# A change to a kernel

A Trainium2 kernel in raw Bass for eight cores. Each change is traced through the code before it is run; then its result is given, and at the end why.

## The inputs

From the reference program:

~~~python
kernel_name = 'mk_recurrent_d1_jaxref_2048_cb9241'
def setup_inputs(seed: int = 0):
    np.random.seed(seed)
    _w = jnp.asarray
    def _L0_attn_setup():
        import jax, jax.numpy as jnp
        import numpy as np
        B, L, DM, H, N = (4, 4096, 2048, 32, 128)
        HD = DM // H
        key = jax.random.key(seed)
        ks = jax.random.split(key, 6)
        x = jax.random.normal(ks[0], (B, L, DM), dtype=jnp.float32)
        Wx = jax.random.normal(ks[1], (DM, 2 * N + H), dtype=jnp.float32) * 0.02
        Wg = jax.random.normal(ks[2], (DM, DM), dtype=jnp.float32) * 0.02
        bg = jnp.zeros((DM,), dtype=jnp.float32)
        Wo = jax.random.normal(ks[3], (DM, DM), dtype=jnp.float32) * 0.02
        A = -1.0 + 0.1 * jax.random.normal(ks[4], (H, N), dtype=jnp.float32)
        Dp = jnp.ones((H,), dtype=jnp.float32)
        return {'x': x, 'Wx': Wx, 'Wg': Wg, 'bg': bg, 'Wo': Wo, 'A': A, 'Dp': Dp}
    _L0_attn_in = _L0_attn_setup()
    def _L0_ffn_setup():
        import jax, jax.numpy as jnp
        import numpy as np
        DIM = 2048
        INNER = 8192
        EPS_RMS = 1e-06
        EPS_Q = 1e-05
        def simple_rms_norm(x, dim):
            rms = jnp.sqrt(jnp.mean(x * x, axis=-1, keepdims=True) + EPS_RMS)
            return x / rms * dim ** (-0.5)
        def activation_quant(x):
            scale = 127.0 / jnp.clip(jnp.max(jnp.abs(x), axis=-1, keepdims=True), EPS_Q)
            return jnp.clip(jnp.round(x * scale), -128, 127) / scale
        def weight_quant(w):
            return jnp.sign(w) * jnp.mean(jnp.abs(w))
        def bit_linear(x, w, b, dim_in):
            x_norm = simple_rms_norm(x, dim_in)
            x_q = activation_quant(x_norm)
            w_q = weight_quant(w)
            return jnp.einsum('bsd,od->bso', x_q, w_q) + b
        key = jax.random.key(seed)
        k1, k2, k3, k4, k5 = jax.random.split(key, 5)
        bound1 = 1.0 / np.sqrt(DIM)
        bound2 = 1.0 / np.sqrt(INNER)
        return {'x': jax.random.normal(k1, (4, 2048, DIM), dtype=jnp.float32), 'w1': jax.random.uniform(k2, (INNER, DIM), jnp.float32, -bound1, bound1), 'b1': jax.random.uniform(k3, (INNER,), jnp.float32, -bound1, bound1), 'w2': jax.random.uniform(k4, (DIM, INNER), jnp.float32, -bound2, bound2), 'b2': jax.random.uniform(k5, (DIM,), jnp.float32, -bound2, bound2)}
    _L0_ffn_in = _L0_ffn_setup()
    _d = {
        "L0_attn_x": _L0_attn_in["x"],
        "L0_attn_Wx": _L0_attn_in["Wx"],
        "L0_attn_Wg": _L0_attn_in["Wg"],
        "L0_attn_bg": _L0_attn_in["bg"],
        "L0_attn_Wo": _L0_attn_in["Wo"],
        "L0_attn_A": _L0_attn_in["A"],
        "L0_attn_Dp": _L0_attn_in["Dp"],
        "L0_ffn_w1": _L0_ffn_in["w1"],
        "L0_ffn_b1": _L0_ffn_in["b1"],
        "L0_ffn_w2": _L0_ffn_in["w2"],
        "L0_ffn_b2": _L0_ffn_in["b2"],
    }
    _x0 = _d["L0_attn_x"]
    _d["L0_attn_x"] = jax.random.normal(jax.random.fold_in(jax.random.key(seed), 1), (4, 2048, 2048), dtype=_x0.dtype)
    del _x0
    return _d
~~~

## The kernel

This version passes the check below. Parts that the changes do not touch are left out, as marked.

~~~python
import numpy as np
import ml_dtypes
from contextlib import ExitStack
import concourse.bass as bass
import concourse.mybir as mybir
from concourse.bass_utils import run_bass_kernel_spmd
F32 = mybir.dt.float32
BF16 = mybir.dt.bfloat16
I32 = mybir.dt.int32
AF = mybir.ActivationFunctionType
ALU = mybir.AluOpType
AX = mybir.AxisListType
B_, T, D = 4, 2048, 2048
H, N, HD = 32, 128, 64
INNER = 8192
TOWN = 1024
NCORES = 8
SQD = float(np.sqrt(D))
MAGIC = 12582912.0
def build_program():
    nc = bass.Bass("TRN2", target_bir_lowering=False)
    def dram(name, shape, dt, kind="ExternalInput"):
        return nc.dram_tensor(name, shape, dt, kind=kind).ap()
# ... lines 24 to 33 left out
    w2_hbm = dram("w2blk", [64, 128, 2048], F32)
# ... lines 35 to 44 left out
    EARLY = [[(0, 0)], [(0, 1)], [(1, 0), (1, 1), (0, 2)], [(1, 2), (0, 3), (1, 3)],
             [(2, 0), (2, 1), (0, 4), (1, 4)], [(2, 2), (2, 3), (0, 5), (1, 5)],
             [(2, 4), (2, 5), (0, 6), (1, 6)], [(2, 6), (0, 7), (1, 7), (2, 7)]]
    NE = sum(len(tile) for tile in EARLY)
    GROUPS = [g for tile in EARLY for g in tile] + [(ib, t) for ib in range(3, 16) for t in range(8)]
    BLOCK_END = [max(n for n, g in enumerate(GROUPS) if g[0] == ib) + 1 for ib in range(16)]
    def early_groups(L):
        first = sum(len(g) for g in EARLY[:L])
        return range(first, first + len(EARLY[L]))
    def sign_of(n):
        return 4 * (n // 8 + 1) + (n % 8) // 2 if n % 2 == 0 and n // 8 < 15 else None
    def resum_of(n):
        return (n - 65) // 4 if n >= 65 and n % 4 == 1 else None
    def own_turn(n):
        return n - 32 if 32 <= n < 40 else None
    def other_factors_of(n):
        if n in (32, 36):
            return 8 + (n - 32) // 4
        return 10 + (n - 44) // 2 if 44 <= n < 56 and n % 2 == 0 else None
    def other_turn(n):
        return 8 + (n - 41) // 2 if 41 <= n < 56 and n % 2 else None
    def turn_of(n):
        return own_turn(n) if own_turn(n) is not None else other_turn(n)
    def proj_step(n):
        return n - 56 if 56 <= n < 60 else None
    U0 = 61
    def unit_of(n):
        return n - U0 if U0 <= n < U0 + 64 else None
    def weigh_of(n):
        return (n - U0 - 4) // 2 if n >= U0 + 4 and (n - U0) % 2 == 0 else None
    def ysum_of(n):
        return (n - U0 - 6) // 2 if n >= U0 + 6 and (n - U0) % 2 == 0 else None
# ... lines 77 to 87 left out
    ORDER2 = []
# ... lines 89 to 92 left out
    SIGNS2 = [sum(s for _, s, _ in ORDER2[:i + 1]) for i in range(len(ORDER2))]
    SUMS2 = [sum(a for _, _, a in ORDER2[:i + 1]) for i in range(len(ORDER2))]
    PLACE2 = {q: i for i, (q, sign, _) in enumerate(ORDER2) if sign}
    LAST_SUM = max(i for i in range(len(ORDER2)) if ORDER2[i][2])
    def sums_upto(q):
        return [i for i in range(PLACE2[q] + 1) if ORDER2[i][2]]
    def f2_tile_end(db, t):
        return 8 * (16 * db + 15) + t + 1 if db < 3 else 8 * 60 + 4 * (t + 1)
    with ExitStack() as ctx:
        base = nc.sbuf_base
        base = (base + 31) // 32 * 32
        def sb(name, at, cols, dt):
            return nc.alloc_sbuf_tensor_at(name, [128, cols], dt, offset=base + at)
        KB = 1024
        ls = sb("ls", 0, 48, F32)
        magic = sb("magic", 192, 1, F32)
        qsm = sb("qsm", 256, 128, F32)
        eyeb = sb("eyeb_t", 768, 128, BF16)
        At = sb("At_t", 1024, 32, F32)
        Dpc = sb("Dpc_t", 1152, 16, F32)
# ... lines 113 to 117 left out
        onesf = sb("onesf", 2688, 128, F32)
        hs = sb("hs", 3200, 24, F32)
        maskc = sb("maskc_t", 3328, 1, F32)
        pexp = sb("pexp", 3360, 2, F32)
# ... lines 122 to 142 left out
        d_t = [sb(f"d{i}", (134 + 4 * i) * KB, TOWN, F32) for i in range(6)]
        a_t = [sb("a0", 158 * KB, TOWN, F32), sb("a1", 162 * KB, TOWN, F32), sb("a2", 190 * KB, TOWN, F32)]
        yhl = sb("yhl", 194 * KB, TOWN, BF16)
        WgB = [sb("WgB0", 196 * KB, 2048, BF16), sb("WgB1", 201 * KB, 2048, BF16), sb("WgB2", 190 * KB, 2048, BF16)]
        gt = sb("gt", 134 * KB, TOWN, F32)
        sf = sb("sf", 138 * KB, TOWN, F32)
        yfB = sb("yfB", 158 * KB, 16 * TOWN, BF16)
        b1B = sb("b1B_t", 6 * KB, INNER, F32)
        row = sb("row", 102 * KB, INNER, F32)
        k2c = [sb(f"k2c{i}", (134 + 2 * i) * KB, 1024, BF16) for i in range(2)]
        sev = [sb("sev0", 138 * KB, 512, F32), sb("sev1", 140 * KB, 512, F32), sb("sev2", 4 * KB, 512, F32)]
        WoB = [sb("WoB0", 142 * KB, 16 * 512, BF16), sb("WoB1", 190 * KB, 16 * 512, BF16)]
        k2T = ([sb(f"k2T{i}", (38 + 16 * i) * KB, INNER, BF16) for i in range(4)]
               + [sb("k2T4", 158 * KB, INNER, BF16), sb("k2T5", 174 * KB, INNER, BF16),
                  sb("k2T6", 142 * KB, INNER, BF16), sb("k2T7", 190 * KB, INNER, BF16)])
        w2f = [sb(f"w2f{i}", (6 + 8 * i) * KB, 2048, F32) for i in range(3)]
        sg2 = [sb(f"sg2_{i}", at * KB, 2048, BF16) for i, at in enumerate((30, 34, 102, 106))]
        b2B = [sb(f"b2B{i}", (118 + 2 * i) * KB, 512, F32) for i in range(2)]
        al2B = sb("al2B", 3584, 128, F32)
        zb8 = [sb(f"zb8_{i}", (126 + 2 * i) * KB, 512, F32) for i in range(8)]
        zb = [sb(f"zb{i}", at * KB, 512, F32) for i, at in enumerate((110, 112, 114, 116, 122, 124))]
        sin = [sb(f"sin{i}", (126 + 2 * i) * KB, 512, F32) for i in range(4)]
        xin = [sb(f"xin{i}", (134 + 2 * i) * KB, 512, F32) for i in range(4)]
        sin8 = [sb(f"sin8_{i}", (6 + 2 * i) * KB, 512, F32) for i in range(8)]
        xin8 = [sb(f"xin8_{i}", (22 + 2 * i) * KB, 512, F32) for i in range(4)]
        pm = ctx.enter_context(nc.psum_tensor("pm", [128, 4096], F32))
        pmb = pm.bitcast(BF16)
        def S(name):
            return ctx.enter_context(nc.semaphore(name))
# ... lines 172 to 175 left out
        st, pw_done = S("ln_stat"), S("pw_done")
        magic_set, q1a_done = S("magic_set"), S("q1a_done")
        bn_done, pin_done, nb_done, mm_done = S("bn_done"), S("pin_done"), S("nb_done"), S("mm_done")
        xn_done, v_done, k1_done = S("xn_done"), S("v_done"), S("k1_done")
# ... lines 180 to 184 left out
        s1_out = [S(f"s1_out{i}") for i in range(4)]
        al_v, al_p = S("al_dve"), S("al_pe")
        wx_in, sel_in = S("wx_in"), S("sel_in")
        pB_done, pE_done, pC_done = S("pB_done"), S("pE_done"), S("pC_done")
        eB_set, e_set, hi_set, lo_set, C_set = S("eB_set"), S("e_set"), S("hi_set"), S("lo_set"), S("C_set")
        pu_done, dm_done, ln_done, ex_done, dd_done = S("pu_done"), S("dm_done"), S("ln_done"), S("ex_done"), S("dd_done")
        sc_done, yp_done, py_done = S("sc_done"), S("yp_done"), S("py_done")
        yhi_set, ylo_set = S("yhi_set"), S("ylo_set")
        wg_in = [S(f"wg_in{i}") for i in range(3)]
        pg_done, pyb_done, gt_done, sf_done, yf_done = S("pg_done"), S("pyb_done"), S("gt_done"), S("sf_done"), S("yf_done")
        b1_in = S("b1_in")
        row_in = [S(f"row_in{i}") for i in range(4)]
        z_done, ge_done, sq2_done, mx_done = S("z_done"), S("ge_done"), S("sq2_done"), S("mx_done")
        hst, pw2_done = S("row_stat"), S("pw2_done")
        q1_done, q2_done, tp_done, tev_done = S("q1_done"), S("q2_done"), S("tp_done"), S("tev_done")
        wo_in = [S(f"wo_in{i}") for i in range(2)]
        wo_done, sev_done = S("wo_done"), S("sev_done")
        s_out = [S(f"s_out{i}") for i in range(3)]
        w2_in, w2p_in = [S(f"w2_in{i}") for i in range(3)], [S(f"w2p_in{i}") for i in range(3)]
        sgn2, abs2, f2_done = S("sgn2"), S("abs2"), S("f2_done")
        ev2_dve, ev2_act = S("ev2_dve"), S("ev2_act")
        S2_out = [S(f"S2_out{i}") for i in range(8)]
        al2_v, al2_out, al2_in = S("al2_dve"), S("al2_out"), S("al2_in")
        b2_in = [S(f"b2_in{i}") for i in range(2)]
# ... lines 209 to 215 left out
        def bank(b):
            return pm[:, b * 512:(b + 1) * 512]
        def bank_bf(b):
            return pmb[:, b * 1024:(b + 1) * 1024]
        def w2_ready(i):
            first = PLACE2[48]
            if i < first:
                return w2_in[i % 3], 16 * (i // 3 + 1)
            return w2p_in[i % 3], 16 * ((i - first) // 3 + 1)
        def s_place(v):
            return sin[v % 4] if v < 24 else sin8[v - 24]
        def x_place(v):
            return xin[v % 4] if v < 24 else xin8[v - 24] if v < 28 else xin[v - 28]
        def s_ready(v):
            return (s_in[v % 4], 16 * (v // 4 + 1)) if v < 24 else (s8_in[v - 24], 16)
        def x_ready(v):
            return (xf_in[v % 4], 16 * (v // 4 + 1)) if v < 24 else (x8_in[v - 24], 16)
        def gate_banks(c):
            return pm[:, 3072:4096] if c % 2 else pm[:, 0:1024]
        def spread_banks(c):
            return pm[:, 2048:3072] if c % 2 else pm[:, 1024:2048]
        def sl_of(ib):
            return sl[ib] if ib < 4 else sl[ib % 2]
        def xl_ready(L):
            if L < 3:
                return xh_in[L], 16
            if L < 8:
                return xo_in[L % 3], 16 * (L // 3)
            return x_in[L % 2], 16 * ((L - 8) // 2 + 1)
        def x_tile(L):
            return xo[L % 3] if L < 8 else xt[L % 2]
        def normed_tile(L):
            return xno[L] if L < 8 else xnb[L % 2]
        def w1_ready(i):
            return w1_in[i % 3], 16 * (i // 3 + 1)
        def wo_of(t):
            return range((0, 10, 18, 25, 32)[min(t, 4)], (10, 18, 25, 32, 32)[min(t, 4)])
        def wo_bank(u):
            return bank((0, 1, 2, 3, 6, 7)[u % 6])
        def by_chunks(dst, i, half):
            return dst.rearrange("p (k t) -> p k t", k=16)[:, 8 * half:8 * half + 8, i * 128:(i + 1) * 128]
        def src_bank(b):
            return bank_bf(b).rearrange("p (k t) -> p k t", k=8)
        @block.sync
        def _(e):
            for i, (q, sign, summed) in enumerate(ORDER1):
                if i < 2:
                    e.dma_start(out=xo[i][:], in_=x_hbm[TOWN + i * 128:TOWN + (i + 1) * 128, :]).then_inc(xh_in[i], 16)
# ... lines 264 to 270 left out
                        e.wait_ge(resum1, RESUMS1[i - 3])
                e.dma_start(out=w1f[i % 3][:], in_=w1_hbm[q]).then_inc(w1_in[i % 3], 16)
            e.wait_ge(f1_done, 128)
            for i in range(4):
                e.wait_ge(s1_out[i], 16 * 32)
            e.dma_start(out=b1B[:], in_=b1B_hbm).then_inc(b1_in, 16)
            e.wait_ge(sgn1, 64)
            e.wait_ge(abs1, 48)
            e.wait_ge(resum1, 16)
            for t in range(8):
                for c in range(4):
                    if t >= 1:
                        e.wait_ge(q2_done, 8 * (t - 1) + 2 * c + 2)
                    e.dma_start(out=row[:, c * 2048:(c + 1) * 2048].rearrange("p (b i) -> p b i", b=4),
                                in_=S1_hbm[t, 4 * c:4 * c + 4].rearrange("b p i -> p b i")).then_inc(row_in[c], 16)
            e.wait_ge(z_done, 32)
            def b2_load(db):
                e.dma_start(out=b2B[db % 2][:], in_=b2B_hbm[:, db * 512:(db + 1) * 512]).then_inc(b2_in[db % 2], 16)
            def final_loads(v):
                db, t = v // 8, v % 8
                if v in (8, 16):
                    e.wait_ge(fz_done, v)
                    b2_load(db + 1)
                if v == 0:
                    for i in range(8):
                        e.wait_ge(S2_out[i], 16 * 3)
                if db < 3:
                    if v >= 6:
                        e.wait_ge(o_out[v % 6], 16 * (v // 6))
                    e.dma_start(out=zb[v % 6][:], in_=S2_hbm[v]).then_inc(z_in[v % 6], 16)
                    if v >= 4:
                        e.wait_ge(ms_done, v - 3)
                elif v == 24:
                    e.wait_ge(sgn2, 64)
                e.dma_start(out=s_place(v)[:], in_=s_hbm[v]).then_inc(s_ready(v)[0], 16)
                if 4 <= v < 24:
                    e.wait_ge(ax_done, v - 3)
                if v == 28:
                    e.wait_ge(ax_done, 24)
                e.dma_start(out=x_place(v)[:],
                            in_=x_hbm[TOWN + t * 128:TOWN + (t + 1) * 128, db * 512:(db + 1) * 512]
                            ).then_inc(x_ready(v)[0], 16)
            def store_out(v):
                e.wait_ge(ax_done, v + 1)
                e.dma_start(out=out_hbm[(v % 8) * 128:(v % 8 + 1) * 128, (v // 8) * 512:(v // 8 + 1) * 512],
                            in_=zb[v % 6][:]).then_inc(o_out[v % 6], 16)
            for i in range(PLACE2[48]):
                if i >= 3:
                    e.wait_ge(sgn2, SIGNS2[i - 3])
                    e.wait_ge(abs2, SUMS2[i - 3])
                e.dma_start(out=w2f[i % 3][:], in_=w2_hbm[ORDER2[i][0]]).then_inc(w2_in[i % 3], 16)
                if i == 8:
                    e.wait_ge(q2_done, 64)
                    for j in range(3):
                        e.wait_ge(s_out[j], 16 * (11, 11, 10)[j])
                    b2_load(0)
                    b2_load(1)
            for v in range(32):
                final_loads(v)
                if v >= 3:
                    store_out(v - 3)
            for v in range(29, 32):
# ... lines 333 to 336 left out
        def _(e):
            for dst, src in ((eyeb, eyeb_hbm), (At, At_hbm), (Dpc, Dpc_hbm), (bgc, bgc_hbm), (onehot, onehot_hbm)):
                e.dma_start(out=dst[:], in_=src).then_inc(const_in, 16)
            e.dma_start(out=maskc[:64], in_=maskc_hbm).then_inc(const_in, 16)
            def sign1(q):
                ib, i = q // 4, PLACE1[q]
                if q % 4 == 0 and ib >= 4:
                    e.wait_ge(f1_done, BLOCK_END[ib - 4 if ib < 6 else ib - 2])
                e.wait_ge(*w1_ready(i))
                e.activation(out=sl_of(ib)[:, (q % 4) * 2048:(q % 4 + 1) * 2048], in_=w1f[i % 3][:],
                             func=AF.Sign).then_inc(sgn1, 1)
            def resum(q):
                i = REPLACE1[q]
                e.wait_ge(*w1_ready(i))
                e.activation(out=w1f[i % 3][:], in_=w1f[i % 3][:], func=AF.Abs,
                             accum_out=aw1[:, q:q + 1]).then_inc(resum1, 1)
            def store1(n):
                ib, t = GROUPS[n]
                e.wait_ge((ev1_dve, ev1_act)[n % 2], n // 2 + 1)
                e.dma_start(out=S1_hbm[t, ib], in_=ev1[n % 4][:]).then_inc(s1_out[n % 4], 16)
            def evict1(n):
                if n % 2:
                    e.wait_ge(f1_done, n + 1)
                    if n >= 4:
                        e.wait_ge(s1_out[n % 4], 16 * (n // 4))
                    e.activation(out=ev1[n % 4][:], in_=bank(n % 4), func=AF.Copy).then_inc(ev1_act, 1)
                    store1(n - 1)
                    store1(n)
            def normed(L):
                o = 24 * (L % 2)
                e.wait_ge(nb_done, L + 1)
                if L >= 10:
                    e.wait_ge(tr_done, 2 * (L - 1))
                elif L >= 8:
                    e.wait_ge(v_done, 8)
                    e.wait_ge(xn_done, 8)
                e.activation(out=normed_tile(L)[:], in_=x_tile(L)[:], func=AF.Identity, scale=ls[:, o + 10:o + 11],
                             bias=ls[:, o + 12:o + 13]).then_inc(xn_done, 1)
            def evict_xn(L):
                if L == 0:
                    e.wait_ge(f1_done, max(BLOCK_END[2:4]))
                if L == 8:
                    e.wait_ge(tr_done, 16)
                e.wait_ge(tr_done, 2 * L + 1)
                e.activation(out=by_chunks(xnT_ow if L < 8 else xnT_ot, L % 8, 0), in_=src_bank(4),
                             func=AF.Copy).then_inc(evx_a, 1)
            for q in range(3):
                sign1(q)
            for L in range(8):
# ... lines 386 to 393 left out
                for half in range(2):
                    e.wait_ge(trk_done, 2 * L + half + 1)
                    e.activation(out=by_chunks(k1T, L, half), in_=src_bank(6 + half), func=AF.Copy).then_inc(evk, 1)
            for n in early_groups(7):
                evict1(n)
            def project(p):
# ... lines 400 to 402 left out
                if p == 0:
                    e.wait_ge(xn_done, 16)
                e.activation(out=eB[:, c0:c0 + 512], in_=bank(6), func=AF.Exp).then_inc(eB_set, 1)
                e.wait_ge(pE_done, p + 1)
                if p >= 1:
                    e.wait_ge(lo_set, p)
                if idx < 2:
                    e.activation(out=etmp[:64], in_=bank(7)[:64], func=AF.Exp, bias=maskc[:64, 0:1]).then_inc(e_set, 1)
                else:
                    e.activation(out=etmp[:64], in_=bank(7)[:64], func=AF.Exp).then_inc(e_set, 1)
            def unit(r):
                h, d, a = r // 2, d_t[r % 6], a_t[r % 3]
                e.wait_ge(dm_done, r + 1)
                e.activation(out=d[:], in_=d[:], func=AF.Ln, bias=1.0).then_inc(ln_done, 1)
                e.wait_ge(ln_done, r + 1)
                if r >= 3:
                    e.wait_ge(sc_done, r - 2)
                e.activation(out=a[:], in_=d[:], func=AF.Exp, scale=At[:, h:h + 1]).then_inc(ex_done, 1)
                e.wait_ge(ex_done, r + 1)
                e.activation(out=d[:], in_=d[:], func=AF.Square).then_inc(dd_done, 1)
            for n in range(NE, 128):
                L, p, r = other_factors_of(n), proj_step(n), unit_of(n)
# ... lines 425 to 439 left out
            for c in range(16):
                e.wait_ge(pg_done, c + 1)
                if c >= 1:
                    e.wait_ge(yf_done, c)
                e.activation(out=gt[:], in_=gate_banks(c), func=AF.Sigmoid, bias=bgc[:, c:c + 1]).then_inc(gt_done, 1)
            def wo_evict(u):
                e.wait_ge(wo_done, u + 1)
                if u >= 3:
                    e.wait_ge(s_out[u % 3], 16 * (u // 3))
                e.activation(out=sev[u % 3][:], in_=wo_bank(u), func=AF.Copy).then_inc(sev_done, 1)
                e.wait_ge(sev_done, u + 1)
                e.dma_start(out=s_hbm[u], in_=sev[u % 3][:]).then_inc(s_out[u % 3], 16)
            for t in range(8):
                us = list(wo_of(t))
                for c in range(4):
                    n = 4 * t + c
                    rc = row[:, c * 2048:(c + 1) * 2048]
                    e.wait_ge(z_done, n + 1)
                    e.activation(out=rc, in_=rc, func=AF.Gelu).then_inc(ge_done, 1)
                for c in range(4):
                    n = 4 * t + c
                    e.wait_ge(ge_done, n + 1)
                    if n >= 1:
                        e.wait_ge(sq2_done, n)
                    if c == 0 and t >= 1:
                        e.wait_ge(hst, 6 * t)
                    if c == 0 and t == 4:
                        e.wait_ge(wo_done, 32)
                    e.activation(out=k2T[t][:, 0:2048], in_=row[:, c * 2048:(c + 1) * 2048], func=AF.Square,
                                 accum_out=hs[:, c:c + 1]).then_inc(sq2_done, 1)
                if t == 7:
                    for q in range(2):
                        e.wait_ge(w2_in[q], 16)
                        e.activation(out=sg2[q][:], in_=w2f[q][:], func=AF.Sign).then_inc(sgn2, 1)
                for u in us:
                    wo_evict(u)
                if t >= 4:
                    e.wait_ge(hst, 6 * t + 6)
                    e.wait_ge(mx_done, 4 * t + 4)
                    if t == 4:
                        e.wait_ge(magic_set, 1)
                    for c in (1, 3):
                        rc = row[:, c * 2048:(c + 1) * 2048]
                        e.wait_ge(sq2_done, 4 * t + 4)
                        e.activation(out=rc, in_=rc, func=AF.Identity, scale=hs[:, 13:14],
                                     bias=magic[:, 0:1]).then_inc(q1a_done, 1)
                for p in range(8):
                    n = 8 * t + p
                    e.wait_ge(tp_done, n + 1)
                    e.activation(out=k2T[t][:, p * 1024:(p + 1) * 1024], in_=bank_bf(4 + n % 2), func=AF.Copy).then_inc(tev_done, 1)
            def silu(v):
                e.wait_ge(fz_done, v + 1)
                e.activation(out=zb[v % 6][:], in_=zb[v % 6][:], func=AF.Silu).then_inc(si_done, 1)
            for db in range(4):
                for q in range(16 * db + 3, min(64, 16 * db + 19)) if db else range(2, 19):
                    i = PLACE2[q]
                    e.wait_ge(*w2_ready(i))
                    if q < 4:
                        e.wait_ge(q2_done, 64)
                    else:
                        e.wait_ge(f2_done, 8 * (q - 3))
                    e.activation(out=sg2[q % 4][:], in_=w2f[i % 3][:], func=AF.Sign).then_inc(sgn2, 1)
                    if q >= 53:
                        for v in (2 * (q - 53), 2 * (q - 53) + 1):
                            silu(v)
                if db < 3:
                    for t in range(1, 8, 2):
                        v = 8 * db + t
# ... lines 508 to 510 left out
                        else:
                            for i in range(2):
                                e.wait_ge(s_out[i], 16 * 11)
                        e.activation(out=zb8[v % 8][:], in_=bank(t), func=AF.Copy).then_inc(ev2_act, 1)
            for v in range(22, 32):
                silu(v)
        @block.vector
        def _(e):
            ns = 0
            e.memset(onesf[:], 1.0).then_inc(ones_set, 1)
            def abs_sum1(q):
                i = PLACE1[q]
                e.wait_ge(*w1_ready(i))
                e.reduce_sum(out=aw1[:, q:q + 1], in_=w1f[i % 3][:], axis=AX.X, apply_absolute_value=True).then_inc(abs1, 1)
            def evict1(n):
                if n % 2 == 0:
                    e.wait_ge(f1_done, n + 1)
                    if n >= 4:
                        e.wait_ge(s1_out[n % 4], 16 * (n // 4))
                    e.tensor_copy(ev1[n % 4][:], bank(n % 4)).then_inc(ev1_dve, 1)
            def evict_xn(L):
                e.wait_ge(tr_done, 2 * L + 2)
                if L == 0:
                    e.wait_ge(f1_done, max(BLOCK_END[2:4]))
                e.tensor_copy(by_chunks(xnT_ow if L < 8 else xnT_ot, L % 8, 1), src_bank(5)).then_inc(evx_d, 1)
            def moments(L):
                o = 24 * (L % 2)
                e.wait_ge(*xl_ready(L))
                for j in range(4):
                    e.bn_stats(out=bnb[:, 6 * j:6 * j + 6], in_=x_tile(L)[:, j * 512:(j + 1) * 512]).then_inc(bn_done, 1)
                e.wait_ge(bn_done, 5 * L + 4)
                if L >= 2:
                    e.wait_ge(xn_done, L - 1)
                e.bn_aggr(out=ls[:, o + 4:o + 6], in_=bnb[:]).then_inc(bn_done, 1)
                e.wait_ge(bn_done, 5 * L + 5)
            for L in range(8):
                o = 24 * (L % 2)
                def c_(i, w=1):
                    return ls[:, o + i:o + i + w]
                def evict_early(halves):
                    ev = [n for n in early_groups(L - 1) if n % 2 == 0] if L else []
                    for n in ev[:1] if halves == 0 else ev[1:]:
                        evict1(n)
# ... lines 554 to 561 left out
                evict_early(0)
                e.tensor_reduce(out=c_(3), in_=x_tile(L)[:], axis=AX.X, op=ALU.min).then_inc(mm_done, 1)
                e.wait_ge(mm_done, 2 * L + 2)
                e.tensor_sub(c_(13), c_(4), c_(3)).then_inc(st, 1)
# ... lines 566 to 585 left out
                e.tensor_scalar(out=k1b[L % 2][:], in0=vq[:], scalar1=MAGIC, scalar2=MAGIC, op0=ALU.add,
                                op1=ALU.subtract).then_inc(k1_done, 1)
                evict_early(1)
            for n in early_groups(7):
                evict1(n)
            def other_factors(L):
                o = 24 * (L % 2)
                moments(L)
                e.tensor_scalar(out=ls[:, o + 7:o + 8], in0=ls[:, o + 5:o + 6], scalar1=1e-5, scalar2=None,
                                op0=ALU.add).then_inc(pin_done, 1)
            def other_bias(L):
                o = 24 * (L % 2)
                e.wait_ge(pw_done, L + 1)
                e.scalar_tensor_tensor(out=ls[:, o + 12:o + 13], in0=ls[:, o + 4:o + 5], scalar=-1.0,
                                       in1=ls[:, o + 10:o + 11], op0=ALU.mult, op1=ALU.mult).then_inc(nb_done, 1)
            def project(p):
                idx = (2, 3, 0, 1)[p]
                c0 = idx * 512
                e.wait_ge(e_set, p + 1)
                e.tensor_copy(ehl[:64, c0:c0 + 512], etmp[:64]).then_inc(hi_set, 1)
                e.wait_ge(hi_set, p + 1)
                e.tensor_sub(ehl[32:64, c0:c0 + 512], etmp[32:64], ehl[32:64, c0:c0 + 512]).then_inc(lo_set, 1)
                if idx >= 2:
                    e.wait_ge(pC_done, p + 1)
                    e.tensor_copy(Cfm[:, p * 512:(p + 1) * 512], bank(6)).then_inc(C_set, 1)
# ... lines 611 to 622 left out
            def scan(r):
                d = d_t[r % 6]
                e.wait_ge(ex_done, r + 1)
                e.wait_ge(dd_done, r + 1)
                if r % 2:
                    e.wait_ge(sc_done, r)
                e.tensor_tensor_scan(out=d[:], data0=a_t[r % 3][:], data1=d[:],
                                     initial=d_t[(r - 1) % 6][:, TOWN - 1:TOWN] if r % 2 else 0.0,
                                     op0=ALU.mult, op1=ALU.add).then_inc(sc_done, 1)
            def weigh(h):
                e.wait_ge(sc_done, 2 * h + 2)
                if h == 0:
                    e.wait_ge(C_set, 2)
                d = d_t[(2 * h + 1) % 6]
                e.tensor_mul(d[:], d[:], Cfm[:]).then_inc(yp_done, 1)
# ... lines 638 to 658 left out
            e.wait_ge(resum1, 16)
            e.reduce_sum(out=alphas[:, 82:83], in_=aw1[:, 0:64], axis=AX.X).then_inc(al_v, 1)
            e.wait_ge(py_done, 32)
            e.tensor_copy(yhl[:64], pm[:64, 3072:4096]).then_inc(yhi_set, 1)
# ... lines 663 to 674 left out
            e.tensor_scalar(out=a1col[:, 0:8], in0=qsm[:, 64:72], scalar1=bank(4)[:, 0:1],
                            scalar2=1.0 / (127.0 * INNER * D * SQD), op0=ALU.mult, op1=ALU.mult).then_inc(al_v, 1)
            e.wait_ge(al_v, 2)
            e.wait_ge(b1_in, 16)
            for t in range(8):
                for c in range(4):
                    rc = row[:, c * 2048:(c + 1) * 2048]
                    e.wait_ge(row_in[c], 16 * (t + 1))
                    e.scalar_tensor_tensor(out=rc, in0=rc, scalar=a1col[:, t:t + 1], in1=b1B[:, c * 2048:(c + 1) * 2048],
                                           op0=ALU.mult, op1=ALU.add).then_inc(z_done, 1)
                for c in range(4):
                    e.wait_ge(ge_done, 4 * t + c + 1)
                    e.reduce_max(out=hs[:, 4 + c:5 + c], in_=row[:, c * 2048:(c + 1) * 2048], axis=AX.X,
                                 apply_absolute_value=True).then_inc(mx_done, 1)
                e.wait_ge(mx_done, 4 * t + 4)
                e.reduce_max(out=hs[:, 8:9], in_=hs[:, 4:8], axis=AX.X).then_inc(hst, 1)
                e.wait_ge(sq2_done, 4 * t + 4)
                e.reduce_sum(out=hs[:, 9:10], in_=hs[:, 0:4], axis=AX.X).then_inc(hst, 1)
                e.wait_ge(hst, 6 * t + 2)
                e.tensor_scalar(out=hs[:, 11:12], in0=hs[:, 9:10], scalar1=1.0, scalar2=1e-6 * INNER,
                                op0=ALU.mult, op1=ALU.add).then_inc(hst, 1)
                e.wait_ge(pw2_done, t + 1)
                e.tensor_scalar(out=a1col[:, 8 + t:9 + t], in0=hs[:, 8:9], scalar1=hs[:, 10:11], scalar2=1e-5,
                                op0=ALU.mult, op1=ALU.max).then_inc(hst, 1)
                e.wait_ge(hst, 6 * t + 4)
                e.reciprocal(out=hs[:, 12:13], in_=a1col[:, 8 + t:9 + t]).then_inc(hst, 1)
                e.wait_ge(hst, 6 * t + 5)
                e.tensor_scalar(out=hs[:, 13:14], in0=hs[:, 12:13], scalar1=127.0, scalar2=hs[:, 10:11],
                                op0=ALU.mult, op1=ALU.mult).then_inc(hst, 1)
                e.wait_ge(hst, 6 * t + 6)
                for c in range(4):
                    rc = row[:, c * 2048:(c + 1) * 2048]
                    if t >= 4 and c % 2:
                        e.wait_ge(q1a_done, 2 * (t - 4) + c // 2 + 1)
                    else:
                        e.tensor_scalar(out=rc, in0=rc, scalar1=hs[:, 13:14], scalar2=MAGIC, op0=ALU.mult,
                                        op1=ALU.add).then_inc(q1_done, 1)
                        e.wait_ge(q1_done, 4 * t + c + 1 if t < 4 else 16 + 2 * (t - 4) + c // 2 + 1)
                    for p in range(2):
                        n = 8 * t + 2 * c + p
                        if n >= 2:
                            e.wait_ge(tp_done, n - 1)
                        e.tensor_scalar(out=k2c[p][:], in0=row[:, (2 * c + p) * 1024:(2 * c + p + 1) * 1024],
                                        scalar1=MAGIC, scalar2=None, op0=ALU.subtract).then_inc(q2_done, 1)
            done = 0
            for db in range(3):
                for i in sums_upto(16 * db + 18)[done:]:
                    q = ORDER2[i][0]
                    e.wait_ge(*w2_ready(i))
                    e.reduce_sum(out=aw1[:, 64 + q:65 + q], in_=w2f[i % 3][:], axis=AX.X,
                                 apply_absolute_value=True).then_inc(abs2, 1)
                    done += 1
                if db == 2:
                    e.wait_ge(abs2, 64)
                    e.reduce_sum(out=alphas[:, 81:82], in_=aw1[:, 64:128], axis=AX.X).then_inc(al2_v, 1)
                for t in range(0, 8, 2):
# ... lines 731 to 734 left out
                    else:
                        for i in range(2):
                            e.wait_ge(s_out[i], 16 * 11)
                    e.tensor_copy(zb8[v % 8][:], bank(t)).then_inc(ev2_dve, 1)
            e.wait_ge(al2_in, 16)
# ... lines 740 to 744 left out
            def times_s(v):
                e.wait_ge(si_done, v + 1)
                e.wait_ge(*s_ready(v))
                e.tensor_mul(zb[v % 6][:], zb[v % 6][:], s_place(v)[:]).then_inc(ms_done, 1)
            def plus_x(v):
                e.wait_ge(ms_done, v + 1)
                e.wait_ge(*x_ready(v))
                e.tensor_add(zb[v % 6][:], zb[v % 6][:], x_place(v)[:]).then_inc(ax_done, 1)
# ... lines 753 to 772 left out
        def _(e):
# ... lines 774 to 785 left out
            def turn(L):
                e.wait_ge(xn_done, L + 1)
                for half in range(2):
                    if L >= 1:
                        e.wait_ge((evx_a, evx_d)[half], L)
                    for k in range(8 * half, 8 * half + 8):
                        m = e.transpose(bank_bf(4 + half)[:, (k % 8) * 128:(k % 8 + 1) * 128],
                                        normed_tile(L)[:, k * 128:(k + 1) * 128], eyeb[:])
                    m.then_inc(tr_done, 1)
# ... lines 795 to 806 left out
            def project(p):
# ... lines 808 to 815 left out
                else:
                    e.wait_ge(C_set, min(p, 2))
                    e.wait_ge(eB_set, p)
                    e.wait_ge(e_set, p)
# ... lines 820 to 840 left out
            def y_sum(h):
                if h == 0:
                    e.wait_ge(eB_set, 4)
                    e.wait_ge(e_set, 4)
                e.wait_ge(yp_done, h + 1)
                for tc in range(2):
                    m = e.matmul(bank(6 + tc)[:64], onehot[:, 31 - h:95 - h],
                                 d_t[(2 * h + 1) % 6][:, tc * 512:(tc + 1) * 512], start=(h == 0), stop=(h == H - 1))
                m.then_inc(py_done, 1)
# ... lines 850 to 888 left out
            e.wait_ge(sf_done, 16)
            e.wait_ge(al_v, 1)
            e.wait_ge(ones_set, 1)
            e.matmul(bank(4)[:, 0:1], onesf[:], alphas[:, 82:83], start=True, stop=True).then_inc(al_p, 1)
            def wo_group(u):
                db, t = u // 8, u % 8
                if u == 0:
                    e.wait_ge(ev1_dve, 64)
                    e.wait_ge(ev1_act, 64)
                if u == 0:
                    e.wait_ge(yf_done, 16)
                if t == 0:
                    e.wait_ge(wo_in[db % 2], 16 * (db // 2 + 1))
                if u >= 6:
                    e.wait_ge(sev_done, u - 5)
                for k in range(16):
                    m = e.matmul(wo_bank(u), yfB[:, k * TOWN + t * 128:k * TOWN + (t + 1) * 128],
                                 WoB[db % 2][:, k * 512:(k + 1) * 512], start=(k == 0), stop=(k == 15))
                m.then_inc(wo_done, 1)
            for t in range(8):
                for u in wo_of(t):
                    wo_group(u)
                for p in range(8):
                    n = 8 * t + p
                    e.wait_ge(q2_done, n + 1)
                    if n >= 2:
                        e.wait_ge(tev_done, n - 1)
                    if n == 0:
                        e.wait_ge(al_v, 2)
                    for k in range(8):
                        m = e.transpose(bank_bf(4 + n % 2)[:, k * 128:(k + 1) * 128], k2c[p % 2][:, k * 128:(k + 1) * 128], eyeb[:])
                    m.then_inc(tp_done, 1)
            def group2(q, t):
                db, g = q // 16, q % 16
                if q == 0:
                    e.wait_ge(tev_done, 64)
                    e.wait_ge(sev_done, 32)
                elif g == 0:
                    e.wait_ge((ev2_dve, ev2_act)[t % 2], 4 * (db - 1) + t // 2 + 1)
                for c in range(4):
                    ic = 4 * g + c
                    m = e.matmul(bank(t), k2T[t][:, ic * 128:(ic + 1) * 128], sg2[q % 4][:, c * 512:(c + 1) * 512],
                                 start=(ic == 0), stop=(ic == 63))
                m.then_inc(f2_done, 1)
            for q in range(60):
                e.wait_ge(sgn2, q + 1)
                for t in range(8):
                    group2(q, t)
            e.wait_ge(sgn2, 64)
            for t in range(8):
                for q in range(60, 64):
                    group2(q, t)
        @block.gpsimd
        def _(e):
            def x_load(L):
                r0 = TOWN + L * 128 if L < 8 else (L - 8) * 128
                e.dma_start(out=x_tile(L)[:], in_=x_hbm[r0:r0 + 128, :]).then_inc(xl_ready(L)[0], 16)
            e.memset(pexp[:], -0.5).then_inc(exp_set, 1)
            e.memset(magic[:], MAGIC).then_inc(magic_set, 1)
            for L in range(16):
                o = 24 * (L % 2)
# ... lines 950 to 955 left out
                e.tensor_tensor(out=ls[:, o + 10:o + 10 + w], in0=ls[:, o + 7:o + 7 + w], in1=pexp[:, 0:w],
                                op=ALU.pow).then_inc(pw_done, 1)
                if 1 <= L <= 8 and L != 6:
                    e.wait_ge(v_done, L)
                    e.wait_ge(xn_done, L)
# ... lines 961 to 972 left out
            def wg_load(c):
                e.dma_start(out=WgB[c % 3][:], in_=Wg_hbm[c]).then_inc(wg_in[c % 3], 16)
# ... lines 975 to 978 left out
            wg_load(2)
            def wo_load(db):
                if db >= 2:
                    e.wait_ge(wo_done, 8 * (db - 1))
                e.dma_start(out=WoB[db % 2].rearrange("p (k c) -> p k c", k=16),
                            in_=Wo_hbm[:, db * 512:(db + 1) * 512].rearrange("(k p) c -> p k c", p=128)
                            ).then_inc(wo_in[db % 2], 16)
            for c in range(3, 16):
                e.wait_ge(pg_done, c - 2)
                wg_load(c)
                if c == 6:
                    e.wait_ge(py_done, 32)
                    wo_load(0)
            e.wait_ge(pg_done, 16)
            e.wait_ge(pyb_done, 16)
            wo_load(1)
            wo_load(2)
            for t in range(8):
                e.wait_ge(hst, 6 * t + 3)
                if t >= 1:
                    e.wait_ge(pw2_done, t)
                e.tensor_tensor(out=hs[:, 10:11], in0=hs[:, 11:12], in1=pexp[:, 0:1], op=ALU.pow).then_inc(pw2_done, 1)
                if t == 0:
                    wo_load(3)
            def spill(db):
                for t in range(8):
                    v = 8 * db + t
                    e.wait_ge((ev2_dve, ev2_act)[t % 2], 4 * db + t // 2 + 1)
                    e.dma_start(out=S2_hbm[v], in_=zb8[v % 8][:]).then_inc(S2_out[v % 8], 16)
            def w2_load(i):
                e.wait_ge(sgn2, SIGNS2[i - 3])
                e.wait_ge(abs2, SUMS2[i - 3])
                e.dma_start(out=w2f[i % 3][:], in_=w2_hbm[ORDER2[i][0]]).then_inc(w2p_in[i % 3], 16)
            spill(0)
            spill(1)
            for q in range(48, 51):
                w2_load(PLACE2[q])
            e.wait_ge(al2_v, 1)
            e.dma_start(out=al2_hbm.rearrange("o p -> p o"), in_=alphas[:, 81:82]).then_inc(al2_out, 16)
# ... lines 1018 to 1020 left out
            for q in range(51, 64):
                w2_load(PLACE2[q])
    return nc
def host_inputs(full):
# ... lines 1025 to 1032 left out
    A = np.asarray(full["L0_attn_A"], np.float32)
# ... lines 1034 to 1058 left out
    eyeb = np.eye(128).astype(ml_dtypes.bfloat16)
# ... lines 1060 to 1074 left out
def assemble(results):
    out = np.empty((B_, T, D), np.float32)
    for c in range(NCORES):
        b, gg = c // 2, c % 2
        out[b, gg * TOWN:(gg + 1) * TOWN, :] = results[c]["out"]
    return out
def kernel(**inputs):
    in_maps = host_inputs(inputs)
    nc = build_program()
    res = run_bass_kernel_spmd(nc, in_maps, core_ids=list(range(NCORES)))
    return assemble(res.results)
~~~

## The check

Each version is built for the chip and then run in the instruction-level simulator with its race detector on. The run must end, and the outputs must be finite and agree with the reference within bounds. A version can fail by a data race, a semaphore race, a deadlock, NaN or inf, wrong values, a read of memory that it has not written, or a refusal by the build. The simulator fills memory that was never written with NaN and refuses most reads of bytes that still belong to an earlier tile.

## Change 1, to the kernel above

~~~diff
--- before.py
+++ after.py
@@ -149,7 +149,7 @@
         yfB = sb("yfB", 158 * KB, 16 * TOWN, BF16)
         b1B = sb("b1B_t", 6 * KB, INNER, F32)
         row = sb("row", 102 * KB, INNER, F32)
-        k2c = [sb(f"k2c{i}", (134 + 2 * i) * KB, 1024, BF16) for i in range(2)]
+        k2s = [sb(f"k2s{i}", at * KB, 2048, BF16) for i, at in enumerate((134, 138, 102, 106))]
         sev = [sb("sev0", 138 * KB, 512, F32), sb("sev1", 140 * KB, 512, F32), sb("sev2", 4 * KB, 512, F32)]
         WoB = [sb("WoB0", 142 * KB, 16 * 512, BF16), sb("WoB1", 190 * KB, 16 * 512, BF16)]
         k2T = ([sb(f"k2T{i}", (38 + 16 * i) * KB, INNER, BF16) for i in range(4)]
@@ -196,7 +196,7 @@
         row_in = [S(f"row_in{i}") for i in range(4)]
         z_done, ge_done, sq2_done, mx_done = S("z_done"), S("ge_done"), S("sq2_done"), S("mx_done")
         hst, pw2_done = S("row_stat"), S("pw2_done")
-        q1_done, q2_done, tp_done, tev_done = S("q1_done"), S("q2_done"), S("tp_done"), S("tev_done")
+        q1_done, q2_done, k2T_in = S("q1_done"), S("q2_done"), S("k2T_in")
         wo_in = [S(f"wo_in{i}") for i in range(2)]
         wo_done, sev_done = S("wo_done"), S("sev_done")
         s_out = [S(f"s_out{i}") for i in range(3)]
@@ -230,6 +230,10 @@
             return (s_in[v % 4], 16 * (v // 4 + 1)) if v < 24 else (s8_in[v - 24], 16)
         def x_ready(v):
             return (xf_in[v % 4], 16 * (v // 4 + 1)) if v < 24 else (x8_in[v - 24], 16)
+        def k2_place(t, c):
+            if t == 7:
+                return k2s[c][:]
+            return k2T[(1, 2, 3, 6, 5, 6, 7)[t]][:, c * 2048:(c + 1) * 2048]
         def gate_banks(c):
             return pm[:, 3072:4096] if c % 2 else pm[:, 0:1024]
         def spread_banks(c):
@@ -249,7 +253,7 @@
         def w1_ready(i):
             return w1_in[i % 3], 16 * (i // 3 + 1)
         def wo_of(t):
-            return range((0, 10, 18, 25, 32)[min(t, 4)], (10, 18, 25, 32, 32)[min(t, 4)])
+            return range(8 * min(t, 4), 8 * min(t + 1, 4))
         def wo_bank(u):
             return bank((0, 1, 2, 3, 6, 7)[u % 6])
         def by_chunks(dst, i, half):
@@ -277,13 +281,27 @@
             e.wait_ge(sgn1, 64)
             e.wait_ge(abs1, 48)
             e.wait_ge(resum1, 16)
+            def turn_rows(t, c):
+                if c == 0 and t >= 1:
+                    e.wait_ge(k2T_in, 16 * 4 * t)
+                if t == 4 and c == 0:
+                    e.wait_ge(wo_done, 32)
+                e.wait_ge(q2_done, 4 * t + c + 1)
+                e.dma_start_transpose(out=k2T[t].rearrange("p (k r) -> p k r", r=128)[:, 16 * c:16 * c + 16, :],
+                                      in_=k2_place(t, c)).then_inc(k2T_in, 16)
             for t in range(8):
                 for c in range(4):
                     if t >= 1:
-                        e.wait_ge(q2_done, 8 * (t - 1) + 2 * c + 2)
+                        e.wait_ge(q2_done, 4 * (t - 1) + c + 1)
                     e.dma_start(out=row[:, c * 2048:(c + 1) * 2048].rearrange("p (b i) -> p b i", b=4),
                                 in_=S1_hbm[t, 4 * c:4 * c + 4].rearrange("b p i -> p b i")).then_inc(row_in[c], 16)
+                    if t >= 1:
+                        turn_rows(t - 1, c)
             e.wait_ge(z_done, 32)
+            for i in range(3):
+                e.dma_start(out=w2f[i][:], in_=w2_hbm[ORDER2[i][0]]).then_inc(w2_in[i], 16)
+            for c in range(4):
+                turn_rows(7, c)
             def b2_load(db):
                 e.dma_start(out=b2B[db % 2][:], in_=b2B_hbm[:, db * 512:(db + 1) * 512]).then_inc(b2_in[db % 2], 16)
             def final_loads(v):
@@ -314,13 +332,12 @@
                 e.wait_ge(ax_done, v + 1)
                 e.dma_start(out=out_hbm[(v % 8) * 128:(v % 8 + 1) * 128, (v // 8) * 512:(v // 8 + 1) * 512],
                             in_=zb[v % 6][:]).then_inc(o_out[v % 6], 16)
-            for i in range(PLACE2[48]):
-                if i >= 3:
-                    e.wait_ge(sgn2, SIGNS2[i - 3])
-                    e.wait_ge(abs2, SUMS2[i - 3])
+            for i in range(3, PLACE2[48]):
+                e.wait_ge(sgn2, SIGNS2[i - 3])
+                e.wait_ge(abs2, SUMS2[i - 3])
                 e.dma_start(out=w2f[i % 3][:], in_=w2_hbm[ORDER2[i][0]]).then_inc(w2_in[i % 3], 16)
                 if i == 8:
-                    e.wait_ge(q2_done, 64)
+                    e.wait_ge(q2_done, 32)
                     for j in range(3):
                         e.wait_ge(s_out[j], 16 * (11, 11, 10)[j])
                     b2_load(0)
@@ -456,6 +473,9 @@
                     rc = row[:, c * 2048:(c + 1) * 2048]
                     e.wait_ge(z_done, n + 1)
                     e.activation(out=rc, in_=rc, func=AF.Gelu).then_inc(ge_done, 1)
+                    if 1 <= t < 4 and c % 2:
+                        for u in us[c - 1:c + 1]:
+                            wo_evict(u)
                 for c in range(4):
                     n = 4 * t + c
                     e.wait_ge(ge_done, n + 1)
@@ -463,30 +483,23 @@
                         e.wait_ge(sq2_done, n)
                     if c == 0 and t >= 1:
                         e.wait_ge(hst, 6 * t)
-                    if c == 0 and t == 4:
-                        e.wait_ge(wo_done, 32)
-                    e.activation(out=k2T[t][:, 0:2048], in_=row[:, c * 2048:(c + 1) * 2048], func=AF.Square,
+                    e.activation(out=k2s[0][:], in_=row[:, c * 2048:(c + 1) * 2048], func=AF.Square,
                                  accum_out=hs[:, c:c + 1]).then_inc(sq2_done, 1)
                 if t == 7:
                     for q in range(2):
                         e.wait_ge(w2_in[q], 16)
                         e.activation(out=sg2[q][:], in_=w2f[q][:], func=AF.Sign).then_inc(sgn2, 1)
-                for u in us:
+                e.wait_ge(hst, 6 * t + 6)
+                e.wait_ge(mx_done, 4 * t + 4)
+                if t == 0:
+                    e.wait_ge(magic_set, 1)
+                for c in (1, 3):
+                    rc = row[:, c * 2048:(c + 1) * 2048]
+                    e.wait_ge(sq2_done, 4 * t + 4)
+                    e.activation(out=rc, in_=rc, func=AF.Identity, scale=hs[:, 13:14],
+                                 bias=magic[:, 0:1]).then_inc(q1a_done, 1)
+                for u in us if t == 0 else us[4:]:
                     wo_evict(u)
-                if t >= 4:
-                    e.wait_ge(hst, 6 * t + 6)
-                    e.wait_ge(mx_done, 4 * t + 4)
-                    if t == 4:
-                        e.wait_ge(magic_set, 1)
-                    for c in (1, 3):
-                        rc = row[:, c * 2048:(c + 1) * 2048]
-                        e.wait_ge(sq2_done, 4 * t + 4)
-                        e.activation(out=rc, in_=rc, func=AF.Identity, scale=hs[:, 13:14],
-                                     bias=magic[:, 0:1]).then_inc(q1a_done, 1)
-                for p in range(8):
-                    n = 8 * t + p
-                    e.wait_ge(tp_done, n + 1)
-                    e.activation(out=k2T[t][:, p * 1024:(p + 1) * 1024], in_=bank_bf(4 + n % 2), func=AF.Copy).then_inc(tev_done, 1)
             def silu(v):
                 e.wait_ge(fz_done, v + 1)
                 e.activation(out=zb[v % 6][:], in_=zb[v % 6][:], func=AF.Silu).then_inc(si_done, 1)
@@ -495,7 +508,7 @@
                     i = PLACE2[q]
                     e.wait_ge(*w2_ready(i))
                     if q < 4:
-                        e.wait_ge(q2_done, 64)
+                        e.wait_ge(k2T_in, 16 * 32)
                     else:
                         e.wait_ge(f2_done, 8 * (q - 3))
                     e.activation(out=sg2[q % 4][:], in_=w2f[i % 3][:], func=AF.Sign).then_inc(sgn2, 1)
@@ -704,18 +717,27 @@
                 e.wait_ge(hst, 6 * t + 6)
                 for c in range(4):
                     rc = row[:, c * 2048:(c + 1) * 2048]
-                    if t >= 4 and c % 2:
-                        e.wait_ge(q1a_done, 2 * (t - 4) + c // 2 + 1)
+                    if c % 2:
+                        e.wait_ge(q1a_done, 2 * t + c // 2 + 1)
                     else:
                         e.tensor_scalar(out=rc, in0=rc, scalar1=hs[:, 13:14], scalar2=MAGIC, op0=ALU.mult,
                                         op1=ALU.add).then_inc(q1_done, 1)
-                        e.wait_ge(q1_done, 4 * t + c + 1 if t < 4 else 16 + 2 * (t - 4) + c // 2 + 1)
-                    for p in range(2):
-                        n = 8 * t + 2 * c + p
-                        if n >= 2:
-                            e.wait_ge(tp_done, n - 1)
-                        e.tensor_scalar(out=k2c[p][:], in0=row[:, (2 * c + p) * 1024:(2 * c + p + 1) * 1024],
-                                        scalar1=MAGIC, scalar2=None, op0=ALU.subtract).then_inc(q2_done, 1)
+                        e.wait_ge(q1_done, 2 * t + c // 2 + 1)
+                    if c == 0 and t == 3:
+                        e.wait_ge(wo_done, 24)
+                    if c == 0 and t == 4:
+                        e.wait_ge(wo_done, 32)
+                    if c == 0 and t == 5:
+                        e.wait_ge(k2T_in, 16 * 16)
+                    if c == 0 and t == 6:
+                        e.wait_ge(wo_done, 32)
+                    if c == 0 and t == 7:
+                        for j in range(3):
+                            e.wait_ge(s_out[j], 16 * (11, 11, 10)[j])
+                    if c == 2 and t == 7:
+                        e.wait_ge(q2_done, 29)
+                    e.tensor_scalar(out=k2_place(t, c), in0=rc, scalar1=MAGIC, scalar2=None,
+                                    op0=ALU.subtract).then_inc(q2_done, 1)
             done = 0
             for db in range(3):
                 for i in sums_upto(16 * db + 18)[done:]:
@@ -905,24 +927,14 @@
                     m = e.matmul(wo_bank(u), yfB[:, k * TOWN + t * 128:k * TOWN + (t + 1) * 128],
                                  WoB[db % 2][:, k * 512:(k + 1) * 512], start=(k == 0), stop=(k == 15))
                 m.then_inc(wo_done, 1)
-            for t in range(8):
-                for u in wo_of(t):
-                    wo_group(u)
-                for p in range(8):
-                    n = 8 * t + p
-                    e.wait_ge(q2_done, n + 1)
-                    if n >= 2:
-                        e.wait_ge(tev_done, n - 1)
-                    if n == 0:
-                        e.wait_ge(al_v, 2)
-                    for k in range(8):
-                        m = e.transpose(bank_bf(4 + n % 2)[:, k * 128:(k + 1) * 128], k2c[p % 2][:, k * 128:(k + 1) * 128], eyeb[:])
-                    m.then_inc(tp_done, 1)
+            for u in range(32):
+                wo_group(u)
             def group2(q, t):
                 db, g = q // 16, q % 16
                 if q == 0:
-                    e.wait_ge(tev_done, 64)
+                    e.wait_ge(k2T_in, 16 * 32)
                     e.wait_ge(sev_done, 32)
+                    e.wait_ge(al_v, 2)
                 elif g == 0:
                     e.wait_ge((ev2_dve, ev2_act)[t % 2], 4 * (db - 1) + t // 2 + 1)
                 for c in range(4):
@@ -992,14 +1004,13 @@
             e.wait_ge(pg_done, 16)
             e.wait_ge(pyb_done, 16)
             wo_load(1)
-            wo_load(2)
             for t in range(8):
                 e.wait_ge(hst, 6 * t + 3)
                 if t >= 1:
                     e.wait_ge(pw2_done, t)
                 e.tensor_tensor(out=hs[:, 10:11], in0=hs[:, 11:12], in1=pexp[:, 0:1], op=ALU.pow).then_inc(pw2_done, 1)
-                if t == 0:
-                    wo_load(3)
+                if t < 2:
+                    wo_load(2 + t)
             def spill(db):
                 for t in range(8):
                     v = 8 * db + t
~~~

### Trace

1. Hunks in order.
 - `k2c` (two 2 KB tiles at 134, 136 KB) becomes `k2s`, four 4 KB tiles at 134, 138, 102, 106 KB.
 - `tp_done`/`tev_done` go; `k2T_in` comes.
 - `k2_place` gives each turn's staging rows.
 - `wo_of` becomes 8, 8, 8, 8, 0...
 - sync: `turn_rows` uses `dma_start_transpose`; the first three w2 loads move up; the `q2_done` counts shrink.
 - scalar: some `wo_evict` calls move between Gelus; Square writes `k2s[0]`; `q1a` runs for every t; the PSUM copies go.
 - vector: q2 is one op per chunk, with new waits.
 - tensor: transposes go; group2 gets new waits.
 - gpsimd: `wo_load(2)` and `wo_load(3)` move into t = 0 and 1.

2. Is the transpose legal, and is its layout right? Source is [128, 2048] bf16, destination `k2T[t]` viewed as [128, 16, 128]. The Trainium skill's DMA page asks for HWDGE issue, an SBUF destination, a 2-byte dtype, partitions in sixteens and 32-byte alignment. Sync issues it, the tiles are BF16 with 128 partitions, and every offset is a multiple of 4 KB from a 32-aligned base. Row block k of chunk c lands at columns (16c+k)*128, and group2 reads `ic * 128` with ic = 0..63. That is the old placement too: p*1024 + k*128. The skill does not say how the builder takes the three-dimensional output; the shapes name each element once.

3. Can two transposing streams meet? The same page warns of silent corruption between streams. All `dma_start_transpose` calls printed are on sync, so there is one stream; no remote writes are printed.

4. Staging against destination:

| t | staging | destination |
|---|---|---|
| 0 | k2T1 | k2T0 |
| 1 | k2T2 | k2T1 |
| 2 | k2T3 | k2T2 |
| 3 | k2T6 | k2T3 |
| 4 | k2T5 | k2T4 |
| 5 | k2T6 | k2T5 |
| 6 | k2T7 | k2T6 |
| 7 | k2s | k2T7 |

 Destination 1 overwrites staging 0, and `e.wait_ge(k2T_in, 16 * 4 * t)` demands 64 first, all four DMAs of t = 0. Destination 5 overwrites staging 4: 320 demanded. Destination 7 overwrites staging 6: 448. Vector rewrites k2T6 at t = 5 after `k2T_in` 256, turns 0..3.

5. Can partial increments satisfy those counts early? Up to four DMAs share `k2T_in`. The first DMA of turn 4 issues only after 256 has been reached, so only the first sixteen can supply 256. The other thresholds are likewise the total issued so far, and 512 is the final total. Every count needs each contributing DMA to finish.

6. Overlap with the Wo phase. k2T6 is 142..158 KB, as is `WoB0`; k2T7 is 190..206, as is `WoB1`; k2T4 and k2T5 cover `yfB`, 158..190.
 - WoB0 serves db 0 and 2, last unit 23. Vector at t = 3 waits `wo_done` 24, and no later load targets WoB0.
 - k2T5 at t = 4 and k2T7 at t = 6 wait 32.
 - The first write to k2T4 is `turn_rows(4, 0)`, which waits `wo_done` 32 itself.

7. `k2s` overlaps. `k2s[1]` covers sev0 and sev1. Units mod 3 give 11, 11 and 10 stores, matching the `s_out` waits at t = 7, c = 0; c = 1 follows on vector. `k2s[2]` and `k2s[3]` are bytes 102..110 KB, row chunk 0. Before c = 2 vector waits `q2_done` 29 = 28+1, the read of chunk 0. Scalar's Square reads were covered by `sq2_done` 32. No row load for t = 8 exists.

8. `k2s[0]`, 134..138 KB, was `gt`. Square now writes it from scalar at t = 0. Could the last gate product still be reading gt? Scalar had waited `yf_done` only to 15. Square follows `z_done`, which vector increments after the gate work; sigmoid's `yf_done` waits and gate/spread code place that work earlier. The gate body is left out. The Trainium skill gives VectorE a strict FIFO whose next op starts after the pipe empties, so the earlier read is over before the z op signals. Successive Squares wait `sq2_done` n. At t = 7 vector writes `k2s[0]` after `sq2_done` 32.

9. Semaphore arithmetic. q1 increments twice per t: c = 0 waits 2t+1, c = 2 waits 2t+2; at t = 7 that is 15, 16. `q1a_done` has the same counts. q2 reaches 4t+c+1, and sync's reload of chunk c for t waits 4(t-1)+c+1. At t = 1, c = 0: 1; at t = 7, c = 3: 28. Final 32, as at `i == 8`. Both q1 forms precede q2 with a wait.

10. Deadlock, t = 0. Scalar waits `hst` 6 before evicting units 0..7. Vector needs `pw2_done` 1; gpsimd performs pow before `wo_load(2)`, so the pow does not depend on eviction. Scalar then evicts, PE reaches `wo_done` 8 and the load goes.

 t = 1: `us[0:2]` and `us[2:4]` are units 8..11, in WoB1, loaded beforehand. Group 11 needs `sev_done` 6. Gpsimd pows before `wo_load(3)`, which needs `wo_done` 16; group 15 needs `sev_done` 10, available. Nothing in this stretch needs gpsimd's t = 2 pow.

 t = 3: vector's wait for 24 needs group 23, hence `sev_done` 18; units 16..23 are evicted at scalar's t = 2. At t = 4, `wo_done` 32 needs `sev_done` 26, supplied in scalar's t = 3. Each unit 0..31 is evicted once.

11. Deadlock, end. Scalar at t = 7 waits `w2_in` before `q1a`. Sync loads w2 after `z_done` 32 and before `turn_rows(7, c)`, so it does not wait for q2 of t = 7 first. Those z ops need only row loads, issued at sync's t = 7 before `turn_rows(6, c)`; its `q2_done` 25..28 is reached in t = 6. Vector's t = 5 wait for 256 needs turn 3, issued in sync's t = 4 trip, before rows of t = 5 finish loading. No cycle.

12. The w2 and sg2 buffers. w2f is 6..30 KB within `b1B`, whose last read is `z_done` 32. sg2[0] and sg2[1], 30..38, follow through `w2_in`. sg2[2] and sg2[3] are `k2s[2]` and `k2s[3]`; q = 2, 3 now wait `k2T_in` 512, so the transposes have read them. zb8 reaches 142 KB over `k2s`, but its eviction follows group2, which follows 512. b2B in row waits `q2_done` 32.

13. PSUM. The removed transposes carried `al_v` 2, protecting bank 4's alpha. group2 at q = 0 now waits `al_v` 2, `sev_done` 32 and `k2T_in` 512 before bank 0. Bank 5 was spread only, covered by `sf_done` 16 on PE. All group2 operands are complete.

14. `magic` is now read at t = 0, and `e.wait_ge(magic_set, 1)` moved to t = 0. The tile at byte 192 clears ls (0..192). Scalar's q1a waits `hst` 6t+6, so hs[:,13] is ready.

15. Weighing: no fault is met. The riskiest new access is the staging reuse by transposes, closed by `e.wait_ge(k2T_in, 16 * 4 * t)`; next is Square over gt, closed by vector FIFO before `z_done`. What remains open is the builder's reading of the transpose output view. The forecast is a pass.

Verdict before the run: it passes the check (chance of passing: 77 in 100).

### Result

The version passed the check. It also gave the right result on a Trainium2 chip.

## Why change 1 passed

A near version deadlocked:

~~~text
DeadlockException: Deadlock detected!
simulate(): machine quiescent with 5 timeline(s) still parked — deadlock:
  Core 0: DVE waits for PL, PL waits for PE, PE waits for ACT, ACT waits for DVE.
  Core 0: DVE is stuck at I-4205 (EventSemaphore, just before kernel.py:710): pw2_done (Sem180) is 0 and must be >= 1. PL I-11677 (TensorTensor, kernel.py:1012) would add 1, but comes 3 instructions after I-11674, where PL is stuck; 7 more instructions would add to it.
[cut]
~~~

From that version to this one:

~~~diff
--- before.py
+++ after.py
@@ -1005,5 +1005,4 @@
             e.wait_ge(pyb_done, 16)
             wo_load(1)
-            wo_load(2)
             for t in range(8):
                 e.wait_ge(hst, 6 * t + 3)
@@ -1011,6 +1010,6 @@
                     e.wait_ge(pw2_done, t)
                 e.tensor_tensor(out=hs[:, 10:11], in0=hs[:, 11:12], in1=pexp[:, 0:1], op=ALU.pow).then_inc(pw2_done, 1)
-                if t == 0:
-                    wo_load(3)
+                if t < 2:
+                    wo_load(2 + t)
             def spill(db):
                 for t in range(8):
~~~

The easiest break is the Wo phase at t = 0. Scalar now waits `e.wait_ge(hst, 6 * t + 6)` before evicting units 0..7. Vector reaches that count only after `e.wait_ge(pw2_done, t + 1)`, and gpsimd supplies `pw2_done`.

In this version the pow precedes `wo_load(2 + t)`, so no eviction is needed first. At t = 1 the second load needs `wo_done` 16. Unit 15 then needs `sev_done` 10, which units 0..7 plus 8 and 9 give; the latter are evicted between Gelus, before the next `hst` wait.

The near version put `wo_load(2)` before the loop, with `e.wait_ge(wo_done, 8 * (db - 1))`, here 8. Six units run freely. Unit 6 needs `sev_done` 1, which scalar withholds until `hst` 6. The message gives exactly this ring: DVE, PL, PE, ACT, DVE, with `pw2_done` 0 and the pow 3 instructions beyond the stuck one.

The old kernel also had `wo_load(2)` there. It was safe because at t = 0 scalar evicted units 0..9 with no `hst` wait ahead of them. The deciding rule is the code's: each engine executes its waits in program order. The message confirms it.

The trace in hindsight. Step 10 decided it, with "the pow does not depend on eviction".

Step 2 is false: "every offset is a multiple of 4 KB". 134 and 38 are multiples of 2 KB only; 32-byte alignment still holds. Step 13 is false: "Bank 5 was spread only". `evict_xn` reads `src_bank(5)` and `turn` writes `bank_bf(4 + half)`. Step 8 is false as worded: "next op starts after the pipe empties". The VectorE page adds that an op that is not held starts earlier.

Step 8 also rests on left-out gate lines. Step 4 never asked who last used k2T1..k2T3, now staged one turn sooner; those declarations are partly left out. The passing check covers that and the transpose view, and the correct chip run found no harm.

To carry over. When evictions move behind a statistic that another engine computes, check that this engine's queue has no earlier wait, such as a weight reload, that needs those evictions; count how many units run before the first eviction is required.
